# A change to a kernel

A Trainium2 kernel in raw Bass. Each change is traced through the code before it is run; then its result is given, and at the end why.

## The inputs

From the reference program:

~~~python
kernel_name = 'mk_decoder_preln_d1_seqx_r4_24f6f0'
~~~

The reference program's inputs, by name, type and shape:

~~~text
x: float32 [2, 1024, 256]
ctx_1024: float32 [2, 77, 256]
L0_attn_qkv_w: float32 [256, 768]
L0_attn_qkv_b: float32 [768]
L0_attn_out_w: float32 [256, 256]
L0_attn_out_b: float32 [256]
L0_attn_g_attn: float32 [256]
L0_attn_b_attn: float32 [256]
L0_attn_g1: float32 [256]
L0_attn_b1: float32 [256]
L0_attn_g2: float32 [256]
L0_attn_b2: float32 [256]
L0_attn_w_ctx: float32 [256, 256]
L0_attn_w_x: float32 [256, 256]
L0_attn_b_inl: float32 [256]
L0_attn_ff_w1: float32 [256, 1024]
L0_attn_ff_b1: float32 [1024]
L0_attn_ff_w2: float32 [1024, 256]
L0_attn_ff_b2: float32 [256]
L0_xattn_Wq: float32 [256, 256]
L0_xattn_bq: float32 [256]
L0_xattn_Wk: float32 [256, 256]
L0_xattn_bk: float32 [256]
L0_xattn_Wv: float32 [256, 256]
L0_xattn_bv: float32 [256]
L0_xattn_Wo: float32 [256, 256]
L0_xattn_bo: float32 [256]
L0_ffn_W_in: float32 [2040, 256]
L0_ffn_b_in: float32 [2040]
L0_ffn_W_out: float32 [256, 2040]
~~~

## The kernel

This version passes the check below. Parts that the changes do not touch are left out, as marked.

~~~python
from contextlib import ExitStack
import concourse.bass as bass
from concourse import mybir
F32 = mybir.dt.float32
F32R = mybir.dt.float32r
BF16 = mybir.dt.bfloat16
ALU = mybir.AluOpType
ACT = mybir.ActivationFunctionType
AX_X = mybir.AxisListType.X
P = 128
BATCH, SEQ, D = 2, 1024, 256
TOK = BATCH * SEQ
KT = D // P
CH = 512
NCH = TOK // CH
TPC = CH // P
HEADS, HD = 16, 16
CTX = 77
CTXP = 78
FF = 1024
FT = FF // P
# ... lines 22 to 28 left out
XQUADS = BATCH * KT * 2
XROWS = 3 * 2 * HD
CK = BATCH * CTXP
# ... lines 32 to 42 left out
QUADS = HT // 4
ITS = KT * BATCH
def layer(nc, a, out_t):
# ... lines 46 to 51 left out
    with ctx:
# ... lines 53 to 58 left out
        def sem(name):
            return ctx.enter_context(nc.semaphore(name))
# ... lines 61 to 76 left out
        stage = sb("stage", [P, QUADS, SEQ])
# ... lines 78 to 86 left out
        def v_(name, i=0, rows=P):
            at = VEC[name][0] + i
            return vec[0:rows, at:at + 1]
# ... lines 90 to 110 left out
        kbd = sb("kbd", [P, P // HD, KT * CK], F32R)
        wx4 = sb("wx4", [P, KT, 4 * D])
        sel = sb("sel", [P, 2 * P], BF16)
        xk2 = sb("xk2", [P, 2, KT, 4, CK], F32R)
        xvq = sb("xvq", [P, BATCH, KT * P // HD, 32])
        xsums = sb("xsums", [P, BATCH * KT, SEQ // HD])
        xrecip = sb("xrecip", [P, BATCH * KT, SEQ // HD])
# ... lines 118 to 124 left out
        xq2 = sb("xq2", [P, 3, 2, SEQ], F32R, s_xq2)
        s_xq2.close()
        early = sb("early", [P, 2, SEQ])
        ctx_t = early[:, 0, 0:KT * CK].rearrange("p (k n) -> p k n", k=KT)
        xk_hi = early[:, 0, KT * CK:2 * KT * CK].rearrange("p (k n) -> p k n", k=KT)
# ... lines 130 to 136 left out
        nrm_hi = sb("nrm_hi", [P, NCH, KT, CH])
# ... lines 138 to 143 left out
        xq_b[0] = sb("xq_b0", [P, 2, KT, SEQ], F32, s_late)
# ... lines 145 to 154 left out
        xq_b[1] = sb("xq_b1", [P, 2, KT, SEQ], F32, s_late)
        quot_b = [sb(f"quot_b{b}", [P, 2, KT, SEQ], F32, s_late) for b in range(BATCH)]
# ... lines 157 to 160 left out
        hid, hid_lo = with_low("hid", [P, FT, CH])
        hid_hi = sb("hid_hi", [P, FT, CH])
        wff, wff_lo = with_low("wff", [P, KT * FF + FT * D])
        wff_hi = sb("wff_hi", [P, KT * FF + FT * D])
        tree_hi = sb("tree_hi", [P, 2, KT, CH])
        xk_raw = stage[:].rearrange("p h n -> p (h n)")[:, 0:KT * 4 * CK]\
            .rearrange("p (m s n) -> p m s n", m=KT, s=4)
        x_in = [sem(f"x_in{c}") for c in range(NCH)]
        c_in, w_in3, w_out3, w_late, x0_in, out_st = [
            sem(n) for n in ("c_in", "w_in3", "w_out3", "w_late", "x0_in", "out_st")]
        passed = sem("passed")
        zeros_set, ones_set = sem("zeros_set"), sem("ones_set")
        wt_bias_in = sem("wt_bias_in")
        consts, wx01_ready = sem("consts"), sem("wx01_ready")
        class Norm:
            total, mean, d_ready, sq, sqs, var, sd, rs, bc = [
                sem(f"ln_{s}") for s in ("total", "mean", "d_ready", "sq", "sqs", "var", "sd", "rs", "bc")]
            def __init__(self, at, src, ready, per, d, bank, signals, gain=None, plus=0,
# ... lines 179 to 181 left out
                self.at = at * NCH
                self.out, self.scaled, self.hi = [sem(f"ln{at + 1}_{n}") if n in signals else None
                                                  for n in ("out", "scaled", "hi")]
            def square(self, c):
                return self.scratch[:, :, c % 2 * CH:(c % 2 + 1) * CH]
            def sum_of(self, what, c):
                return self.scratch[:, what, (2 + c % 2) * CH:(3 + c % 2) * CH]
        res1, res2, res4, res5 = sem("res1"), sem("res2"), sem("res4"), sem("res5")
# ... lines 190 to 192 left out
        ln4 = Norm(3, res, res4, 2, nrm, lambda c: 6 + c % 2, ("out",), plus=2)
        ln5 = Norm(4, res, res5, 2, nrm, lambda c: (7, 5, 3, 3)[c], ("out", "scaled", "hi"))
        rs2, r1sq, v2, sd2, xl_ready, b1_set = [
            sem(n) for n in ("rs2", "r1sq", "v2", "sd2", "xl_ready", "b1_set")]
        qk_ps, qk_hi, qk_free, v_ps, v_done = [sem(n) for n in ("qk_ps", "qk_hi", "qk_free", "v_ps", "v_done")]
        qk_st = [sem(f"qk_st{half}") for half in range(2)]
        xq_ps, xq_hi_s, xq_free, xk_ps, xk_hi_s, xk_free, xv_ps, xv_done = [
            sem(n) for n in ("xq_ps", "xq_hi_s", "xq_free", "xk_ps", "xk_hi_s", "xk_free", "xv_ps", "xv_done")]
        xk_in, xkeys = sem("xk_in"), sem("xkeys")
# ... lines 202 to 208 stand in the diff
            sem(n) for n in ("y_ready", "z_ps", "u_ready", "lag_ready", "c_ps", "c_ready", "z_set")]
        wff_in, wff_h, wff_l, ff1_ps, gelu, hid_h, hid_l, ff2_ps, x0_added = [sem(n) for n in (
            "wff_in", "wff_h", "wff_l", "ff1_ps", "gelu", "hid_h", "hid_l", "ff2_ps", "x0_added")]
        xattn_ready, xo_ps = sem("xattn_ready"), sem("xo_ps")
        lg_ps, silu_ready, dec_ready, cnt_ps, msk_ready, msk_h, msk_l, out_ps, tree_out, wt_h, wt_l = [
            sem(n) for n in ("lg_ps", "silu_ready", "dec_ready", "cnt_ps", "msk_ready", "msk_h", "msk_l", "out_ps",
                             "tree_out", "wt_h", "wt_l")]
        wt_in = [sem(f"wt_in{i}") for i in range(2)]
        class Attention:
            def __init__(self, name, steps, units, lead, causal, keys, width, scratch, bufs, recip_qd):
# ... lines 219 to 223 left out
                self.ld1, self.ld2, self.mrow, self.o_st, self.stage_free = [[sem(f"{name}_{s}{qd}") for qd in range(QUADS)]
                                                           for s in ("ld1", "ld2", "mrow", "o_st", "stage_free")]
                (self.s1_ps, self.s1_free, self.mx, self.mx_ps, self.neg, self.st_ps,
                 self.prob_ready, self.prob_masked, self.vq_ready, self.pv_ps, self.o_done,
                 self.sums_in, self.rec, self.rec_st, self.rec_free, self.den_in, self.num, self.num_last) = [
                    sem(f"{name}_{s}") if causal or s not in ("mx", "prob_masked") else None for s in (
# ... lines 230 to 233 left out
                self.late = {n: sem(f"{name}_{n}_late") for n in self.late_from}
# ... lines 235 to 259 left out
        self_steps = [(c, kt, max(0, (kt - TPC * c) * P), kt >= TPC * c, kt == 0, kt == TPC * (c + 1) - 1)
                      for c in range(SEQ // CH) for kt in range(TPC * (c + 1))]
        self_units = [(kt, i, kt * P, CH, i == kt) for i in range(SEQ // P) for kt in range(i + 1)]
        SA = Attention("sa", self_steps, self_units, 8, True, P, SEQ, (q3, k3, o3, r3),
                       (q1, k1, q2, k2, vq, prob, sums, recip, den, nrm), 0)
        def skewed(*stages, chunks=NCH):
            for step in range(chunks + max(lag for _, lag in stages)):
                for stage, lag in stages:
                    if 0 <= step - lag < chunks:
                        stage(step - lag)
        def cols_of(c):
            return slice(c * CH, (c + 1) * CH)
# ... lines 272 to 277 left out
        class Step:
            def __init__(self, g):
                self.g, self.chunk, self.tree, self.buf = g, g // TREES, g % TREES, g % 2
                self.at = slice(self.chunk * CH, (self.chunk + 1) * CH)
# ... lines 282 to 287 left out
        STEPS = TREES * NCH
        by_batch = [range(b * NCH // BATCH, (b + 1) * NCH // BATCH) for b in range(BATCH)]
        def qk_bank(c, m):
            return bank(5 + (4 * c + m) % 3 if c in by_batch[0] else m)
        UNITS = 2 * NCH
# ... lines 293 to 304 left out
        def cross(n):
            return n // 4, n // 2 % 2, n % 2
# ... lines 307 to 310 left out
        def slot_of(n, i):
            if n == 0:
                return i if i < 8 else 9
            return 8 if (n, i) == (1, 0) else 9 * n + i
# ... lines 315 to 318 left out
        def q_loaded(n):
            return 16 * sum(q_parts(e) + 1 for e in range(n % 3, n + 1, 3))
# ... lines 321 to 348 left out
        def store_parts(sp, out3, part_hi, part_lo, m_of, half, at, done, r_lo):
            for r in range(3):
                part = part_lo if r == r_lo else part_hi
                sp.dma_start(out3[:, r, :, at], part[:, half, m_of, :]).then_inc(done, 16)
        def store_out(eng, A, it, qd):
            eng.wait_ge(A.o_done, 2 * (2 * it + qd) + 3)
            eng.sem_inc(passed, 1)
            eng.dma_start(A.o3[bass.ds(it, 1), 4 * qd:4 * qd + 4].rearrange("o h s d n -> (o h s d) n"),
                          stage[:, qd, :]).then_inc(A.o_st[qd], 16)
# ... lines 358 to 385 left out
        def _(sp):
# ... lines 387 to 398 left out
            def load_first(A, it, qd):
# ... lines 400 to 403 left out
                sp.dma_start(A.q1[0:4 * HD, qd, :].bitcast(F32),
                             A.q3[4 * qd:4 * qd + 4, 0, :, bass.ds(it * SEQ, SEQ)].rearrange("h d t -> d h t"))\
                    .then_inc(A.ld1[qd], 16)
                if A.causal:
                    for h in range(4):
                        sp.dma_start(A.k1[h:4 * HD:4, qd, h, :].bitcast(F32),
                                     k3[4 * qd + h, 0, :, bass.ds(it * SEQ, SEQ)]).then_inc(A.ld1[qd], 16)
            def load_second(A, it, qd):
# ... lines 412 to 415 left out
                at = bass.ds(it * SEQ, SEQ)
# ... lines 417 to 428 left out
            def attention(A, stored, per, store):
# ... lines 430 to 438 left out
                for half in range(2):
                    sp.wait_ge(stored[half], (NCH // 2 + 1) * per)
# ... lines 441 to 458 left out
            sp.wait_ge(attn_ready, NCH)
# ... lines 460 to 465 left out
            for r in range(3):
                for pair in range(4):
                    rows = slice(32 * pair, 32 * pair + 32)
                    sp.dma_start(xk_raw[32 * r:32 * r + 32, :, pair, :], (xk_lo if r == 1 else xk_hi)[rows])\
                        .then_inc(xk_in, 16)
            def load_q(n, at):
                b, m, qd = cross(n)
                for r in range(3):
                    for p in range(2):
                        rows = slice(64 * qd + 32 * p, 64 * qd + 32 * p + 32)
                        sp.dma_start(xq2[32 * r:32 * r + 32, n % 3, p, at].bitcast(F32),
                                     xq_b[b][rows, 1 if r == 2 else 0, m, at]).then_inc(xq2_in[n % 3], 16)
            def load_neg(n):
                sp.wait_ge(xmx_free, slot_of(n, 8) + 1)
                sp.dma_start(xq2[XROWS:XROWS + 2, n % 3, :, :].bitcast(F32), neg_max[:, n % 2, :].bitcast(F32))\
                    .then_inc(xq2_in[n % 3], 16)
            def load_tree(t):
                if t >= 2:
                    sp.wait_ge(wt_in[t % 2], 16 * (t // 2))
                sp.dma_start(raw_of(t), a["wt"][t]).then_inc(wt_in[t % 2], 16)
            sp.wait_ge(xkeys, 2)
            sp.wait_ge(xk_in, 16 * 12)
            for c in range(2):
# ... lines 489 to 513 stand in the diff
            sp.wait_ge(xo_ps, 2 * KT)
            for t in (6, 7):
                load_tree(t)
            for c in range(NCH):
                sp.wait_ge(tree_out, c + 2)
                sp.dma_start(out_t[:, :, c * CH:(c + 1) * CH], res[:, :, c * CH:(c + 1) * CH]).then_inc(out_st, 16)
            sp.wait_ge(out_st, 16 * NCH)
        @block.gpsimd
        def _(pool):
            def preset_keys(k1, k2, nth):
                pool.memset(k1[:].bitcast(F32), 0.0)
                pool.memset(k2[:].bitcast(F32), 0.0).then_inc(zeros_set, 1)
                pool.wait_ge(zeros_set, 3 * nth - 2)
                pool.memset(k2[2 * R2:2 * R2 + 2].bitcast(F32), 1.0).then_inc(ones_set, 1)
                pool.wait_ge(ones_set, 3 * nth - 2)
                for j in range(2):
                    row = k2[2 * R2:2 * R2 + 2, :, :, j, :].rearrange("r b p n -> r (b p) n")
                    pool.tensor_scalar(row, row.bitcast(F32), ident[2 * R2:2 * R2 + 2, 2 * R2 + j:2 * R2 + j + 1],
                                       None, ALU.mult).then_inc(ones_set, 1)
                pool.wait_ge(ones_set, 3 * nth)
            def preset_rest(q1, q2, vq, sums, nth, prob=None):
# ... lines 535 to 538 left out
                pool.memset(sums[:], 1.0).then_inc(zeros_set, 1)
                pool.wait_ge(zeros_set, 3 * nth - 1)
                pool.memset(q2[2 * R2:P].bitcast(F32), 0.0).then_inc(zeros_set, 1)
                pool.wait_ge(zeros_set, 3 * nth)
# ... lines 543 to 549 left out
            def attention(A, vals, ready):
                def copy_values(it, qd):
                    pool.wait_ge(A.pv_ps, 2 * (2 * it + qd) + 2)
                    src = vals[:, bass.ds(it, 1), :, 64 * qd:64 * qd + 64].rearrange("p o t (h d) -> p (o t) h d", h=4)
                    pool.tensor_copy(A.vq[0:A.keys, qd, :, :, 0:HD], src).then_inc(A.vq_ready, 1)
# ... lines 555 to 573 left out
            pool.wait_ge(attn_ready, NCH)
            pool.tensor_scalar(wx01[:], w3[:, :, 2 * D:3 * D], DT * DT, None, ALU.mult).then_inc(wx01_ready, 1)
            pool.memset(xvq[:], 1.0).then_inc(zeros_set, 1)
            pool.wait_ge(zeros_set, 4)
            pool.memset(xk_raw[XROWS:XROWS + 2], 1.0).then_inc(zeros_set, 1)
            pool.wait_ge(zeros_set, 5)
            pool.wait_ge(w_late, 16 * 4)
            pool.tensor_copy(sel[:], sel_f).then_inc(xkeys, 1)
            def split_weights(i):
                pool.wait_ge(wt_in[i % 2], 16 * (i // 2) + 16)
                pool.tensor_copy(rounded(hi_of(i)), raw_of(i)).then_inc(wt_h, 1)
                pool.wait_ge(wt_h, i + 1)
                pool.tensor_tensor(rounded(lo_of(i)), raw_of(i), hi_of(i), ALU.subtract).then_inc(wt_l, 1)
            pool.wait_ge(x0_in, 16)
            for c in range(NCH):
                pool.wait_ge(ln3.d_ready, 2 * (ln3.at + c) + 2)
# ... lines 590 to 618 stand in the diff
                pool.dma_start(xr3[i].rearrange("h (s n) -> (h s) n", s=HD), xrecip[:, i, :]).then_inc(xrec_st, 16)
                pool.wait_ge(xrec_st, 16 * i + 16)
# ... lines 621 to 633 stand in the diff
        def _(act):
            for t, n in ((vec[:], "vec"), (ident[:], "ident"), (caus_f[:], "causal"), (mean_w[:], "mean_w")):
                act.dma_start(t, a[n]).then_inc(c_in, 16)
            act.dma_start(vbias[:], a["vbias"]).then_inc(w_in3, 16)
            act.wait_ge(c_in, 64)
            def square(L):
                def chunk(c):
                    act.wait_ge(L.d_ready, 2 * (L.at + c) + 2)
                    if L.at + c >= 2:
                        act.wait_ge(L.sqs, L.at + c - 1)
                    act.activation(L.square(c), L.d[:, :, cols_of(c)], ACT.Square).then_inc(L.sq, 1)
                return chunk
            def deviation(L):
                def chunk(c):
                    act.wait_ge(L.var, L.at + c + 1)
                    if L.at + c >= 2:
                        act.wait_ge(L.rs, L.at + c - 1)
                    act.activation(sd[:, c % 2, 0, :], bank(L.bank(c), TPC), ACT.Sqrt, bias=v_("eps"))\
                        .then_inc(L.sd, 1)
                return chunk
            def second_deviation(c):
                act.wait_ge(v2, c + 1)
                act.activation(sd[:, c % 2, 1, :], sd[:, c % 2, 1, :], ACT.Sqrt, bias=v_("eps")).then_inc(sd2, 1)
            def first_bias(c):
                for k in range(KT):
                    act.wait_ge(ln1.scaled, 2 * c + k + 1)
                    act.activation(nrm[:, k, cols_of(c)], nrm[:, k, cols_of(c)], ACT.Identity, bias=v_("b_attn", k))\
                        .then_inc(ln1.out, 1)
            def qk_high(c):
                act.wait_ge(qk_st[c % 2], 16 * 12 * (c // 2) + 16 * 12)
                for m in range(4):
                    act.wait_ge(qk_ps, 4 * c + m + 1)
                    act.activation(part_hi[:, c % 2, m, :].bitcast(F32R), qk_bank(c, m), ACT.Identity,
                                   bias=v_("bqk", m)).then_inc(qk_hi, 1)
            for half in range(2):
                act.sem_inc(qk_st[half], 16 * 12)
            skewed((first_bias, 5), (second_deviation, 3), (deviation(ln1), 2), (square(ln1), 1))
            for c in range(NCH):
                qk_high(c)
            def attention(A):
# ... lines 674 to 691 left out
                def read_out(it, qd, c):
# ... lines 693 to 695 left out
                    act.activation(stage[:, qd, c * CH:(c + 1) * CH], bank(4), ACT.Copy).then_inc(A.o_done, 1)
# ... lines 697 to 701 left out
            for half in range(2):
                act.wait_ge(qk_st[half], 16 * 12 * (NCH // 2 + 1))
            attention(SA)
            def attention_out(c):
                for m in range(KT):
                    act.wait_ge(op_ps, 2 * c + m + 1)
                    act.activation(attn_o[:, m, cols_of(c)], bank(2 * (c % 2) + m), ACT.Identity, bias=v_("bo", m))\
# ... lines 709 to 715 left out
            def context_term(c):
                act.wait_ge(c_ps, 2 * c + 2)
                act.wait_ge(res1, c + 1)
                for m in range(KT):
                    act.activation(attn_o[:, m, cols_of(c)], bank(2 * c + m), ACT.Identity, bias=v_("binl", m))\
                        .then_inc(c_ready, 1)
            skewed((first_state, 5), (context_term, 6), (deviation(ln2), 3), (square(ln2), 2), (attention_out, 0))
            def drive(n, u):
                act.wait_ge(z_ps, UNITS * n + 2 * (u // 2) + 2)
                if n > 0:
                    act.wait_ge(lag_ready, UNITS * (n - 1) + u + 1)
                if n == 0:
                    act.activation(state(n + 1)[:, u % 2, unit_at(u)], bank(u), ACT.Tanh, bias=v_("binl", u % 2))\
# ... lines 729 to 731 left out
            def set_context(n, u):
                act.wait_ge(u_ready, UNITS * n + u + 1)
                act.activation(bank(u), attn_o[:, u % 2, unit_at(u)], ACT.Copy).then_inc(z_set, 1)
            for n in range(NITER):
                for c in range(NCH):
# ... lines 737 to 741 left out
                    if n == NITER - 1 and c == 2:
                        square(ln3)(0)
# ... lines 744 to 747 left out
            def third_high(c):
                for k in range(KT):
                    act.wait_ge(ln3.scaled, 2 * c + k + 1)
                    act.activation(rounded(nrm_hi[:, c, k, :]), nrm[:, k, cols_of(c)], ACT.Identity,
                                   bias=v_("b2", k)).then_inc(ln3.hi, 1)
            def context_keys():
                for m in range(KT):
                    act.wait_ge(xk_ps, m + 1)
                    act.activation(xk_hi[:, m, :].bitcast(F32R), bank(4 + m, BATCH * CTXP), ACT.Identity,
                                   bias=v_("xbk", m)).then_inc(xk_hi_s, 1)
            deviation(ln3)(0)
            square(ln3)(1)
            third_high(0)
            deviation(ln3)(1)
# ... lines 762 to 765 left out
            def xq_high(c, m):
                act.wait_ge(xq_ps, 2 * c + m + 1)
                act.wait_ge(x0_added, 2 * NCH)
                act.activation(rounded(xq_part(c, m, 0)), bank(xq_bank(c)), ACT.Identity, bias=v_("xbq", m))\
                    .then_inc(xq_hi_s, 1)
            for c in range(NCH):
                norm, nc = norm_beside(c)
                for m in range(FT + 1):
                    if m < FT:
                        act.wait_ge(ff1_ps, FT * c + m + 1)
                        if m == 0:
                            act.wait_ge(ff2_ps, c + 1)
                        act.activation(hid[:, m, :], bank(ff1_bank(m)), ACT.Gelu, bias=v_("ffb1", m)).then_inc(gelu, 1)
                    if m > 0:
                        act.wait_ge(gelu, FT * c + m + 4)
                        act.activation(rounded(hid_hi[:, m - 1, :]), hid[:, m - 1, :], ACT.Copy).then_inc(hid_h, 1)
                    if m == 3:
                        square(norm)(nc)
                    if m == 5 and c == 3:
                        xq_high(1, 0)
                deviation(norm)(nc)
# ... lines 787 to 791 left out
                if c == 0:
                    third_high(2)
                    square(ln3)(3)
                    deviation(ln3)(3)
                    third_high(3)
            def cross_exp(g):
                for p in range(2):
                    act.wait_ge(xst_ps, 2 * g + p + 1)
                    if g >= 2:
                        act.wait_ge(xpv_ps, g - 1)
                    act.activation(xprob[0:CTX, g % 2, p, :, :], psum[0:CTX, 2 * p:2 * p + 2, :], ACT.Exp, scale=SCALE)\
                        .then_inc(xprob_ready, 1)
            def cross_out(g):
# ... lines 805 to 811 stand in the diff
                cross_exp(g)
                if g > 0:
                    cross_out(g - 1)
                if g == 0:
                    xq_high(2, 1)
                if g == 1:
                    square(ln4)(3)
                if g == 2:
# ... lines 820 to 830 stand in the diff
                if c >= 2:
                    act.wait_ge(lg_ps, TREES * (c - 1))
                act.activation(rounded(tree_hi[:, c % 2]), nrm[:, :, cols_of(c)], ACT.Copy).then_inc(ln5.hi, 1)
            tree_high(0)
            tree_high(1)
# ... lines 836 to 849 left out
            def last_norm(g):
                if g == 6:
                    square(ln5)(2)
                if g == 7:
                    deviation(ln5)(2)
                if g == 9:
                    tree_high(2)
                    square(ln5)(3)
                if g == 10:
                    deviation(ln5)(3)
# ... lines 860 to 863 left out
        def _(dve):
# ... lines 865 to 880 left out
            def total_squares(L):
                def chunk(c):
                    dve.wait_ge(L.sq, L.at + c + 1)
                    if L.at + c >= 2:
                        dve.wait_ge(L.var, L.at + c - 1)
                    dve.tensor_tensor(L.sum_of(1, c), L.square(c)[:, 0], L.square(c)[:, 1], ALU.add).then_inc(L.sqs, 1)
                return chunk
# ... lines 888 to 894 left out
            def scale(L):
                def chunk(c):
                    dve.wait_ge(L.bc, L.at + c + 1)
                    for k in range(KT):
                        at, r = nrm[:, k, cols_of(c)], bank(L.bank(c))
                        if L.gain:
                            dve.scalar_tensor_tensor(at, at, v_(L.gain, k), r, ALU.mult, ALU.mult).then_inc(L.scaled, 1)
                        else:
                            dve.tensor_tensor(at, at, r, ALU.mult).then_inc(L.out, 1)
                return chunk
            dve.wait_ge(c_in, 64)
            dve.tensor_scalar(b1_scaled[:], vec[:, VEC["b1"][0]:VEC["b1"][0] + KT], 1 / (DT * DT), None, ALU.mult)\
                .then_inc(b1_set, 1)
            def invert_first(c):
# ... lines 909 to 914 left out
                dve.tensor_tensor(r2, r, r, ALU.mult).then_inc(r1sq, 1)
                dve.wait_ge(r1sq, c + 1)
                dve.tensor_tensor(sd[:, c % 2, 1, :], r2, bank(ln1.bank(c), TPC), ALU.mult).then_inc(v2, 1)
# ... lines 918 to 920 left out
            def scale_twice(c):
                dve.wait_ge(ln1.bc, c + 1)
                for k in range(KT):
                    at = res[:, k, cols_of(c)]
                    dve.tensor_tensor(at, at, bank(ln1.bank(c)), ALU.mult).then_inc(rs2, 1)
                dve.wait_ge(rs2, 2 * c + 2)
                for k in range(KT):
                    dve.scalar_tensor_tensor(nrm[:, k, cols_of(c)], res[:, k, cols_of(c)], v_("g_attn", k), bank(4),
                                             ALU.mult, ALU.mult).then_inc(ln1.scaled, 1)
# ... lines 930 to 950 left out
            def attention(A, ready, beside=None):
# ... lines 952 to 977 left out
                def negate(it, qd):
# ... lines 979 to 981 left out
                    dve.tensor_scalar(neg_max[:, qd, :], psum[0:32, 7, 0:P], -1.0, None, ALU.mult).then_inc(A.neg, 1)
# ... lines 983 to 1016 left out
                def normalize(c):
# ... lines 1018 to 1030 left out
                    dve.tensor_tensor(num, num, den, ALU.mult).then_inc(ready, 1)
# ... lines 1032 to 1045 left out
            def add_state(c):
                for m in range(KT):
                    dve.wait_ge(y_ready, UNITS * NITER + 2 * c + m + 1)
                    at = res[:, m, cols_of(c)]
                    dve.scalar_tensor_tensor(at, nrm[:, m, cols_of(c)], DT * DT, at, ALU.mult, ALU.add).then_inc(res2, 1)
# ... lines 1051 to 1055 left out
            def advance(n, u):
                now, nxt = state(n)[:, u % 2, unit_at(u)], state(n + 1)[:, u % 2, unit_at(u)]
                dve.wait_ge(u_ready, UNITS * n + u + 1)
                if n == 0:
                    dve.scalar_tensor_tensor(nxt, now, 1 - DT * DT, nxt, ALU.mult, ALU.add).then_inc(y_ready, 1)
                else:
                    dve.wait_ge(lag_ready, UNITS * (n - 1) + u + 1)
                    dve.scalar_tensor_tensor(nxt, lag[:, u % 2, unit_at(u)], DT - 1, nxt, ALU.mult, ALU.add)\
                        .then_inc(y_ready, 1)
            def look_back(n, u):
                dve.wait_ge(y_ready, UNITS * (n + 1) + u + 1)
                dve.scalar_tensor_tensor(lag[:, u % 2, unit_at(u)], state(n + 1)[:, u % 2, unit_at(u)],
                                         -(2 - DT - DT * DT) / (1 - DT), state(n)[:, u % 2, unit_at(u)],
                                         ALU.mult, ALU.add).then_inc(lag_ready, 1)
# ... lines 1070 to 1073 left out
            def context_values():
                for m in range(KT):
                    dve.wait_ge(xk_hi_s, m + 1)
                    dve.scalar_tensor_tensor(xk_lo[:, m, :].bitcast(F32R), bank(4 + m, BATCH * CTXP), v_("xbk", m),
                                             xk_hi[:, m, :], ALU.add, ALU.subtract).then_inc(xk_free, 1)
                for b in range(BATCH):
                    dve.wait_ge(xv_ps, b + 1)
                    dve.wait_ge(zeros_set, 4)
                    dve.tensor_tensor(xvq[0:CTX, b, :, 0:HD], bank(6 + b, D)[0:CTX].rearrange("p (h d) -> p h d", d=HD),
                                      xvbias[0:CTX, :].rearrange("p (h d) -> p h d", d=HD), ALU.add).then_inc(xv_done, 1)
# ... lines 1084 to 1092 left out
            for c in range(NCH):
                if c == 2:
                    center(ln3)(0)
                if c == 3:
                    total_squares(ln3)(0)
# ... lines 1098 to 1105 left out
            total_squares(ln3)(1)
# ... lines 1107 to 1112 left out
            dve.sem_inc(res4, 2)
            def xq_low(c, m):
                dve.wait_ge(xq_hi_s, 2 * c + m + 1)
                dve.scalar_tensor_tensor(rounded(xq_part(c, m, 1)), bank(xq_bank(c)), v_("xbq", m),
                                         xq_part(c, m, 0), ALU.add, ALU.subtract).then_inc(xq_free, 1)
            def cross_max(n, i):
                at = slot_of(n, i)
                dve.wait_ge(xmx_ps, at + 1)
                dve.tensor_reduce(xrow_max[:, n % 2, :].rearrange("q (j p i) -> q p j i", j=2, p=2)[:, :, :, i],
                                  bank(slot_bank(at), 4 * CTXP).rearrange("q (p j k) -> q p j k", p=2, j=2),
                                  AX_X, ALU.max).then_inc(xmx_free, 1)
            def cross_neg(n):
                at = slot_of(n, 8)
                dve.wait_ge(xmx_ps, at + 1)
                if n >= 2:
                    dve.wait_ge(xq2_in[(n - 2) % 3], q_loaded(n - 2))
                dve.tensor_scalar(neg_max[:, n % 2, :], bank(slot_bank(at), P)[0:32], -1.0, None, ALU.mult)\
                    .then_inc(xmx_free, 1)
            for c in range(NCH):
# ... lines 1132 to 1137 left out
                for m in range(FT):
                    dve.wait_ge(hid_h, FT * c + m + 1)
# ... lines 1140 to 1143 left out
                    if m == 4:
                        total_squares(norm)(nc)
# ... lines 1146 to 1154 left out
                if c == 0:
                    center(ln3)(3)
                    third_low(2)
                    for stage in (total_squares, invert, scale):
                        stage(ln3)(3)
# ... lines 1160 to 1162 left out
                if c == 3:
                    for i in range(8):
                        cross_max(0, i)
                    cross_max(1, 0)
                    cross_neg(0)
                    for i in range(1, 8):
                        cross_max(1, i)
                dve.wait_ge(ff2_ps, c + 2)
                dve.wait_ge(x0_added, 2 * c + 2)
                for m in range(KT):
                    at = res[:, m, cols_of(c)]
                    dve.scalar_tensor_tensor(at, bank(4 + m), v_("ffb2", m), at, ALU.add, ALU.add).then_inc(res4, 1)
            def add_cross(c, m):
                dve.wait_ge(xo_ps, 2 * c + m + 1)
                at = res[:, m, cols_of(c)]
# ... lines 1178 to 1188 stand in the diff
                dve.wait_ge(ln5.hi, c + 1)
                at = cols_of(c)
                dve.tensor_tensor(rounded(nrm_lo[:, :, at]), nrm[:, :, at], tree_hi[:, c % 2], ALU.subtract)\
                    .then_inc(ln5.scaled, 1)
            cross_neg(1)
            total(ln4)(3)
            xq_low(2, 0)
            for g in range(2 * XQUADS):
                n, s = g // 2, g % 2
                if s == 0 and 2 <= n + 1 < XQUADS:
                    cross_neg(n + 1)
                if g == 4:
                    scale(ln4)(3)
                if n + 2 < XQUADS:
                    for i in range(4 * s, 4 * s + 4):
                        cross_max(n + 2, i)
                if g == 0:
                    xq_low(2, 1)
                if g == 1:
                    center(ln4)(3)
                if g == 2:
                    total_squares(ln4)(3)
                if g == 3:
                    invert(ln4)(3)
                if g in (4, 5):
# ... lines 1214 to 1242 stand in the diff
                dve.wait_ge(lg_ps, st.g + 1)
                if st.g >= 2:
                    dve.wait_ge(cnt_ps, st.g - 1)
                dve.tensor_scalar(decide[:, st.buf, :], bank(logit_bank(st.g, 0)), wt_bias[:, st.tree, 0:1], 0.0,
                                  ALU.add, ALU.is_gt).then_inc(dec_ready, 1)
            def mask(st):
# ... lines 1249 to 1252 left out
                dve.scalar_tensor_tensor(masked[:, st.buf], psum[:, 4:6, :], 0.0, silu[:, st.buf],
                                         ALU.is_equal, ALU.mult).then_inc(msk_ready, 1)
# ... lines 1255 to 1262 left out
            def last_norm(g):
# ... lines 1264 to 1277 left out
                if g == 7:
                    total_squares(ln5)(2)
# ... lines 1280 to 1285 left out
                if g == 10:
                    total_squares(ln5)(3)
# ... lines 1288 to 1294 left out
        def _(pe):
# ... lines 1296 to 1301 left out
            def variance(L):
                def chunk(c):
                    pe.wait_ge(L.sqs, L.at + c + 1)
                    for t in range(TPC):
                        mm = pe.matmul(bank(L.bank(c))[:, t:t + 1], L.sum_of(1, c)[:, t * P:(t + 1) * P],
                                       mean_w[:, 0:1], start=True, stop=True)
                    mm.then_inc(L.var, 1)
                return chunk
# ... lines 1310 to 1342 left out
            def qk_beside(u):
# ... lines 1344 to 1347 left out
                if u == 33:
                    pe.wait_ge(qk_free, 3 + 4 * NCH)
# ... lines 1350 to 1442 left out
            pe.wait_ge(qk_free, 3 + 4 * NCH // BATCH)
            pe.wait_ge(consts, 1)
            attention(SA, qk_beside)
            def project(w, at, src, ready, per, done, bank_of, read):
                def chunk(c):
# ... lines 1448 to 1450 left out
                    for m in range(KT):
# ... lines 1452 to 1454 left out
                        mm.then_inc(done, 1)
                return chunk
            pe.wait_ge(w_out3, 48)
            def context_part(c):
# ... lines 1459 to 1462 left out
                for m in range(KT):
# ... lines 1464 to 1466 left out
                    mm.then_inc(c_ps, 1)
# ... lines 1468 to 1470 left out
            def xq_projection(c, m):
                pe.wait_ge(ln4.out, 2 * c + 2)
                pe.wait_ge(xq_free, 2 * c + m)
                for k in range(KT):
                    mm = pe.matmul(bank(xq_bank(c)), wx4[:, k, m * P:(m + 1) * P], nrm[:, k, cols_of(c)],
                                   start=k == 0, stop=k == 1)
                mm.then_inc(xq_ps, 1)
            def cross_unit(n, i):
                b, m, qd = cross(n)
                at = slot_of(n, i)
                pe.wait_ge(xkeys, 2)
                pe.wait_ge(xq_hi_s, 2 * (2 * b + i // 4) + m + 1)
                if at >= 2:
                    pe.wait_ge(xmx_free, at - 1)
                else:
                    pe.wait_ge(gelu, FT * NCH + 4)
                pe.matmul(bank(slot_bank(at), 4 * CTXP).rearrange("q (h k) -> q h k", h=4),
                          rounded(xq_b[b][:, 0, m, i * P:(i + 1) * P]),
                          kbd[:, 4 * qd:4 * qd + 4, m * CK + b * CTXP:m * CK + (b + 1) * CTXP],
                          start=True, stop=True).then_inc(xmx_ps, 1)
            def cross_turn(n):
                at = slot_of(n, 8)
                pe.wait_ge(xmx_free, max(at - 1, slot_of(n, 7) + 1))
                pe.transpose(bank(slot_bank(at), P)[0:32], xrow_max[:, n % 2, :], ident[:]).then_inc(xmx_ps, 1)
            def cross_scores(g, p):
# ... lines 1496 to 1504 left out
                mm.then_inc(xst_ps, 1)
            def cross_weigh(g):
# ... lines 1507 to 1509 left out
                if g > 0:
                    pe.wait_ge(xo_done, g)
# ... lines 1512 to 1523 left out
            def advance(n, c):
                pe.wait_ge(y_ready, UNITS * n + 2 * c + 2)
                if n == 0:
                    pe.wait_ge(c_ready, 2 * c + 2)
                else:
                    pe.wait_ge(z_set, UNITS * (n - 1) + 2 * c + 2)
# ... lines 1530 to 1534 left out
            for n in range(NITER):
                for c in range(NCH):
# ... lines 1537 to 1539 left out
            variance(ln3)(0)
            pe.wait_ge(w_late, 16 * 4)
            pe.wait_ge(u_ready, UNITS * NITER - 2)
# ... lines 1543 to 1548 left out
            variance(ln3)(1)
            pe.wait_ge(u_ready, UNITS * NITER)
# ... lines 1551 to 1556 left out
            def beside_last(k):
                if k in (2, 3):
                    for i in range(3 * k - 6, 3 * k - 3):
                        cross_unit(0, i)
                if k == 4:
                    cross_unit(0, 6)
                    cross_unit(0, 7)
                    cross_unit(1, 0)
                if k == 5:
                    cross_turn(0)
                if k in (5, 6, 7):
                    for i in {5: (1, 2), 6: (3, 4, 5), 7: (6, 7)}[k]:
                        cross_unit(1, i)
            pe.wait_ge(wff_l, NITER)
            for c in range(NCH):
                norm, nc = norm_beside(c)
                pe.wait_ge(ln3.out, 2 * c + 2)
                for m in range(FT):
                    pe.wait_ge(gelu, FT * c + m + 1)
                    if c == 0 and m == 3:
                        pe.wait_ge(ln3.scaled, 4)
                    for k in range(KT):
                        at = slice(k * FF + m * P, k * FF + (m + 1) * P)
                        mm = three(pe, bank(ff1_bank(m)), wff_hi[:, at], wff_lo[:, at], nrm_hi[:, c, k, :],
                                   nrm_lo[:, k, cols_of(c)], k == 0, k == KT - 1)
                    mm.then_inc(ff1_ps, 1)
                    if m == 3 and c == 3:
                        xq_projection(1, 0)
# ... lines 1585 to 1590 left out
                pe.wait_ge(res4, 2 * c + 2)
                for k in range(FT):
                    pe.wait_ge(hid_l, FT * c + k + 1)
                    for m in range(KT):
                        at = slice(KT * FF + k * D + m * P, KT * FF + k * D + (m + 1) * P)
                        mm = three(pe, bank(4 + m), wff_hi[:, at], wff_lo[:, at], hid_hi[:, k, :], hid_lo[:, k, :],
                                   k == 0, k == FT - 1)
                    if k == 0:
                        variance(norm)(nc)
                    if k == 1 and c == 3:
                        xq_projection(1, 1)
                    if k == 2:
                        spread_out(norm)(nc)
                    if c == 2 and k in (3, 5):
                        xq_projection(0, (k - 3) // 2)
                    if c == 3:
                        beside_last(k)
# ... lines 1608 to 1616 stand in the diff
                    pe.wait_ge(xq2_in[n % 3], q_loaded(n))
# ... lines 1618 to 1633 stand in the diff
                    pe.wait_ge(xq_free, 6)
                    mean(ln4)(3)
                if g == 2:
                    variance(ln4)(3)
                if g == 3:
# ... lines 1639 to 1662 stand in the diff
                if st.tree == 0:
                    pe.wait_ge(ln5.scaled, st.chunk + 1)
                if st.chunk == 0:
                    pe.wait_ge(wt_l, st.tree + 1)
                hi, lo = hi_of(st.tree), lo_of(st.tree)
# ... lines 1668 to 1675 left out
            def counts(st):
                pe.wait_ge(dec_ready, st.g + 1)
                if st.g == 0:
                    pe.wait_ge(xo_done, 2 * XQUADS)
# ... lines 1680 to 1698 left out
            def last_norm(g):
# ... lines 1700 to 1707 left out
                if g == 6:
                    pe.wait_ge(res5, 2 * NCH)
                    mean(ln5)(2)
                if g == 7:
                    variance(ln5)(2)
# ... lines 1713 to 1717 left out
                if g == 10:
                    variance(ln5)(3)
# ... lines 1720 to 1788 left out
~~~

## The check

Each version is built for the chip and then run in the instruction-level simulator with its race detector on. The run must end, and the outputs must be finite and agree with the reference within bounds. A version can fail by a data race, a semaphore race, a deadlock, NaN or inf, wrong values, a read of memory that it has not written, or a refusal by the build. The simulator fills memory that was never written with NaN and refuses most reads of bytes that still belong to an earlier tile.

## Change 1, to the kernel above

~~~diff
--- before.py
+++ after.py
@@ -202,7 +202,7 @@
         xmx_ps, xmx_free, xst_ps, xprob_ready, xpv_ps, xo_done = [
             sem(n) for n in ("xmx_ps", "xmx_free", "xst_ps", "xprob_ready", "xpv_ps", "xo_done")]
         xq2_in = [sem(f"xq2_in{i}") for i in range(3)]
-        xpack_in = [sem(f"xpack_in{i}") for i in range(2)]
+        xnum_in, xsum_in = [sem(f"xnum_in{i}") for i in range(2)], sem("xsum_in")
         xrec, xrec_st, xden_in = sem("xrec"), sem("xrec_st"), sem("xden_in")
         attn_ready, op_ps, ctx_ready = sem("attn_ready"), sem("op_ps"), sem("ctx_ready")
         y_ready, z_ps, u_ready, lag_ready, c_ps, c_ready, z_set = [
@@ -489,25 +489,36 @@
                 sp.wait_ge(xq_free, 2 * c + 1)
                 for n in range(2):
                     load_q(n, slice(c * CH, (c + 1) * CH))
+            def pack_values(n):
+                b, m, qd = cross(n)
+                sp.wait_ge(xo_done, 2 * n + 2)
+                for h in range(4):
+                    sp.dma_start(quot_b[b][64 * qd + HD * h:64 * qd + HD * h + HD, 0, m, :],
+                                 stage[32 * h:32 * h + HD, qd, :]).then_inc(xnum_in[qd], 16)
             load_neg(0)
-            load_neg(1)
-            for n in range(2, XQUADS):
-                b, m, qd = cross(n)
-                sp.wait_ge(xq_free, 2 * (2 * b + 1) + m + 1)
-                if n == 2:
-                    sp.wait_ge(ff1_ps, FT * NCH)
-                else:
-                    sp.wait_ge(xst_ps, 4 * (n - 2))
-                load_q(n, slice(0, SEQ))
+            for n in range(XQUADS):
+                if n + 1 < XQUADS:
+                    load_neg(n + 1)
+                if n + 2 < XQUADS:
+                    b, m, qd = cross(n + 2)
+                    sp.wait_ge(xq_free, 2 * (2 * b + 1) + m + 1)
+                    if n == 0:
+                        sp.wait_ge(ff1_ps, FT * NCH)
+                    else:
+                        sp.wait_ge(xst_ps, 4 * n)
+                    load_q(n + 2, slice(0, SEQ))
+                if n >= 1:
+                    pack_values(n - 1)
                 if n == 5:
                     sp.wait_ge(xq2_in[0], q_loaded(3))
-                    sp.wait_ge(xmx_ps, slot_of(3, 7) + 1)
                     load_tree(0)
+                if n == 6:
                     load_tree(1)
-                load_neg(n)
-            sp.wait_ge(xq2_in[1], q_loaded(7))
-            for t in (2, 3):
-                load_tree(t)
+                if n == 7:
+                    sp.wait_ge(xq2_in[1], q_loaded(7))
+                    load_tree(2)
+            pack_values(XQUADS - 1)
+            load_tree(3)
             sp.wait_ge(xpv_ps, 2 * XQUADS)
             for t in (4, 5):
                 load_tree(t)
@@ -590,29 +601,24 @@
                 for m in range(KT):
                     pool.tensor_tensor(res[:, m, cols_of(c)], res[:, m, cols_of(c)], x0[:, m, cols_of(c)], ALU.add)\
                         .then_inc(x0_added, 1)
-                if c == 1:
-                    pool.wait_ge(xk_hi_s, KT)
-                    pool.wait_ge(c_ps, UNITS)
-                    for h in range(P // HD):
-                        ins = pool.tensor_scalar(kbd[:, h, :].rearrange("p (k n) -> p k n", k=KT), xk_hi, v_("hmask", h),
-                                                 None, ALU.mult)
-                    ins.then_inc(zeros_set, 1)
-                    pool.wait_ge(xk_in, 16 * 12)
-                    pool.wait_ge(zeros_set, 6)
-                    for j in range(2):
-                        ins = pool.tensor_scalar(xk2[0:XROWS + 2, j].rearrange("p m s n -> p (m s) n"),
-                                                 xk_raw[0:XROWS + 2].rearrange("p m s n -> p (m s) n"),
-                                                 v_("jmask", j, XROWS + 2), None, ALU.mult)
-                    ins.then_inc(xkeys, 1)
-                    pool.wait_ge(xkeys, 2)
-            def pack_cross(n):
+            pool.wait_ge(xk_hi_s, KT)
+            pool.wait_ge(c_ps, UNITS)
+            for h in range(P // HD):
+                ins = pool.tensor_scalar(kbd[:, h, :].rearrange("p (k n) -> p k n", k=KT), xk_hi, v_("hmask", h),
+                                         None, ALU.mult)
+            ins.then_inc(zeros_set, 1)
+            pool.wait_ge(xk_in, 16 * 12)
+            pool.wait_ge(zeros_set, 6)
+            for j in range(2):
+                ins = pool.tensor_scalar(xk2[0:XROWS + 2, j].rearrange("p m s n -> p (m s) n"),
+                                         xk_raw[0:XROWS + 2].rearrange("p m s n -> p (m s) n"),
+                                         v_("jmask", j, XROWS + 2), None, ALU.mult)
+            ins.then_inc(xkeys, 1)
+            pool.wait_ge(xkeys, 2)
+            def pack_sums(n):
                 b, m, qd = cross(n)
-                done = xpack_in[n % 2]
                 pool.wait_ge(xo_done, 2 * n + 2)
-                pool.dma_start(xsums[64 * qd:64 * qd + 64, 2 * b + m, :], stage[HD:P:32, qd, :]).then_inc(done, 16)
-                for h in range(4):
-                    pool.dma_start(quot_b[b][64 * qd + HD * h:64 * qd + HD * h + HD, 0, m, :],
-                                   stage[32 * h:32 * h + HD, qd, :]).then_inc(done, 16)
+                pool.dma_start(xsums[64 * qd:64 * qd + 64, 2 * b + m, :], stage[HD:P:32, qd, :]).then_inc(xsum_in, 16)
             def spread_cross(i):
                 b, m = i // KT, i % KT
                 pool.wait_ge(xrec, i + 1)
@@ -621,13 +627,20 @@
                 pool.dma_start(quot_b[b][:, 1, m, :],
                                xr3[i].rearrange("h (u n) -> h u n", u=1).to_broadcast([HT, HD, SEQ]))\
                     .then_inc(xden_in, 16)
-            for n in range(XQUADS):
-                pack_cross(n)
+            for n in range(4):
+                pack_sums(n)
                 if n % 2 == 1:
                     spread_cross(n // 2)
-                if n in (5, 6):
-                    for t in ((0, 1) if n == 5 else (2, 3)):
-                        split_weights(t)
+            pack_sums(4)
+            pack_sums(5)
+            split_weights(0)
+            spread_cross(2)
+            pack_sums(6)
+            split_weights(1)
+            pack_sums(7)
+            for t in (2, 3):
+                split_weights(t)
+            spread_cross(3)
             for t in range(4, TREES):
                 split_weights(t)
         @block.scalar
@@ -805,7 +818,8 @@
                 n = g // 2
                 act.wait_ge(xpv_ps, g + 1)
                 if n >= 2 and g % 2 == 0:
-                    act.wait_ge(xpack_in[n % 2], 16 * 5 * (n // 2))
+                    act.wait_ge(xnum_in[n % 2], 16 * 4 * (n // 2))
+                    act.wait_ge(xsum_in, 16 * (n - 1))
                 act.activation(stage[:, n % 2, g % 2 * CH:(g % 2 + 1) * CH], bank(4), ACT.Copy).then_inc(xo_done, 1)
             xq_high(2, 0)
             for g in range(2 * XQUADS):
@@ -820,11 +834,10 @@
                     deviation(ln4)(3)
                 if g in (4, 5):
                     xq_high(3, g - 4)
-                if g == 14:
-                    square(ln5)(0)
+                if g in (13, 14):
+                    square(ln5)(g - 13)
+            deviation(ln5)(0)
             cross_out(2 * XQUADS - 1)
-            square(ln5)(1)
-            deviation(ln5)(0)
             deviation(ln5)(1)
             def tree_high(c):
                 act.wait_ge(ln5.out, 2 * c + 2)
@@ -1178,11 +1191,12 @@
                 dve.scalar_tensor_tensor(at, bank(xo_bank(c, m)), v_("xbo", m), at, ALU.add, ALU.add).then_inc(res5, 1)
             def invert_cross(i):
                 b, m = i // KT, i % KT
-                for qd in range(2):
-                    dve.wait_ge(xpack_in[qd], 16 * 5 * (i + 1))
+                dve.wait_ge(xsum_in, 16 * (2 * i + 2))
                 dve.reciprocal(xrecip[:, i, :], xsums[:, i, :]).then_inc(xrec, 1)
             def normalize_cross(c):
                 dve.wait_ge(xden_in, 16 * KT * (c // 2 + 1))
+                for qd in range(2):
+                    dve.wait_ge(xnum_in[qd], 16 * 4 * 2 * (c // 2 + 1))
                 num, den = [quot_b[c // 2][:, i, :, c % 2 * CH:(c % 2 + 1) * CH] for i in range(2)]
                 dve.tensor_tensor(num, num, den, ALU.mult).then_inc(xattn_ready, 1)
             def tree_low(c):
@@ -1214,29 +1228,30 @@
                     xq_low(3, g - 4)
                 if g in (6, 9, 14):
                     invert_cross({6: 0, 9: 1, 14: 2}[g])
-                if g == 12:
+                if g == 11:
                     normalize_cross(0)
                     add_cross(0, 0)
-                if g == 13:
+                if g == 12:
                     normalize_cross(1)
                     add_cross(0, 1)
                     total(ln5)(0)
                     add_cross(1, 0)
-                if g == 14:
+                if g == 13:
                     center(ln5)(0)
                     add_cross(1, 1)
                     total(ln5)(1)
-                if g == 15:
+                if g == 14:
                     total_squares(ln5)(0)
                     center(ln5)(1)
+                if g == 15:
+                    total_squares(ln5)(1)
             invert(ln5)(0)
-            total_squares(ln5)(1)
             scale(ln5)(0)
             tree_low(0)
             invert(ln5)(1)
             scale(ln5)(1)
+            invert_cross(3)
             tree_low(1)
-            invert_cross(3)
             dve.sem_inc(tree_out, 1)
             dve.wait_ge(wt_bias_in, 16)
             def decisions(st):
@@ -1608,9 +1623,8 @@
                     if c == 0 and k in (3, 5, 7):
                         (mean, variance, spread_out)[(k - 3) // 2](ln3)(3)
                 mm.then_inc(ff2_ps, 1)
-            pe.wait_ge(res4, 2 * NCH + 2)
+            xq_projection(2, 0)
             cross_turn(1)
-            xq_projection(2, 0)
             for g in range(2 * XQUADS):
                 n, s = g // 2, g % 2
                 if s == 0:
@@ -1618,16 +1632,17 @@
                     if 2 <= n + 1 < XQUADS:
                         cross_turn(n + 1)
                 cross_scores(g, 0)
+                if g == 0:
+                    pe.wait_ge(res4, 2 * NCH + 2)
                 if n + 2 < XQUADS:
                     cross_unit(n + 2, 4 * s)
                 cross_scores(g, 1)
                 if n + 2 < XQUADS:
                     cross_unit(n + 2, 4 * s + 1)
-                    cross_unit(n + 2, 4 * s + 2)
                 if g > 0:
                     cross_weigh(g - 1)
                 if n + 2 < XQUADS:
-                    cross_unit(n + 2, 4 * s + 3)
+                    cross_unit(n + 2, 4 * s + 2)
                 if g == 0:
                     xq_projection(2, 1)
                 if g == 1:
@@ -1639,24 +1654,27 @@
                     spread_out(ln4)(3)
                 if g in (4, 5):
                     xq_projection(3, g - 4)
-                if g == 12:
+                if n + 2 < XQUADS:
+                    cross_unit(n + 2, 4 * s + 3)
+                if g == 11:
                     pe.wait_ge(xq_free, 8)
                     cross_project(0, 0)
-                if g == 13:
+                if g == 12:
                     pe.wait_ge(xmx_free, slot_of(XQUADS - 1, 8) + 1)
                     cross_project(0, 1)
                     cross_project(1, 0)
-                if g == 14:
+                if g == 13:
                     mean(ln5)(0)
                     pe.wait_ge(res5, 2)
                     cross_project(1, 1)
-                if g == 15:
+                if g == 14:
                     variance(ln5)(0)
                     pe.wait_ge(res5, 3)
                     mean(ln5)(1)
+                if g == 15:
+                    variance(ln5)(1)
             cross_weigh(2 * XQUADS - 1)
             spread_out(ln5)(0)
-            variance(ln5)(1)
             spread_out(ln5)(1)
             pe.wait_ge(xkeys, 1)
             def logits(st):
~~~

### Trace

1. The hunks in order.
 - `xpack_in` (two semaphores) becomes `xnum_in[0..1]` plus a single `xsum_in`.
 - SP gains `pack_values(n)`, with 4 DMAs from `stage` to `quot_b[b][..., 0, m, :]`. The load loop is re-timed, and `load_tree(0..3)` are spread out.
 - Pool moves the `kbd`/`xk2` build after the `x0` loop. `pack_cross` shrinks to `pack_sums` (one DMA), and `split_weights` is interleaved differently.
 - ScalarE's `cross_out` waits on `xnum_in` and `xsum_in`. `square(ln5)` and `deviation(ln5)(0)` move earlier.
 - VectorE's `invert_cross` waits on `xsum_in` and `normalize_cross` waits on `xnum_in`. The final steps move one `g` earlier, and `invert_cross(3)` moves before `tree_low(1)`.
 - TensorE moves the `res4` wait, one `cross_unit` per `g`, and the projections and ln5 work one `g` earlier.

2. Moved Pool block. Does anything in the `x0` loop need `xkeys` at 2? The loop waits on `ln3.d_ready` up to chunk 3. VectorE supplies that in its c == 0 trip through `center(ln3)(3)`. TensorE first waits for `xkeys` at 2 in `cross_unit`, at c == 3. The `zeros_set` count of 6 follows the same Pool order as before. This closes without a cycle.

3. `xnum_in` counts. Each `pack_values` adds 64 to `xnum_in[qd]`, where qd = n % 2.
 - `cross_out` at n = 2 waits for 64 on index 0, which is pack 0. Pack 2 waits for `xo_done` at 6, which comes after `cross_out(5)` and therefore after that wait.
 - At n = 4 the wait is for 128, from packs 0 and 2. Pack 4 needs `xo_done` at 10, again after the wait.
 - At n = 7 the wait is for 192 on index 1, from packs 1, 3 and 5. Pack 7 needs 16.
 - `normalize_cross(0)` wants 128 on both indices. Pack 4 on index 0 follows `cross_out(8)`, which already waited for 128. Pack 5 on index 1 follows `cross_out(10)`, which did the same.
 
 No wait here has a foreign increment available to it.

4. Can SP stall ScalarE?
 - Pack 0 sits in SP trip 1, after `load_neg(2)` (`xmx_free` 27, from `cross_neg(2)` at g = 2) and `xst_ps` at 4. ScalarE needs it in `cross_out(4)`, at its own g = 5.
 - Pack 1 in trip 2 needs `load_neg(3)` (g = 4), `xq_free` at 7 (g = 4) and `xst_ps` at 8. It is needed at g = 7.
 - Pack 2 in trip 3 needs `cross_neg(4)` (g = 6) and is needed at g = 9.
 - Pack 5 in trip 6 needs `cross_neg(7)` (g = 12) and is needed at g = 15.
 
 Each wait is satisfied by an earlier `g`, so no cycle appears.

5. ln5 one `g` earlier. `square(ln5)(0)` at ScalarE g = 13 needs `center(ln5)(0)` at VectorE g = 13, hence `mean(ln5)(0)` at TensorE g = 13. That follows `cross_weigh(12)`, which needs `xo_done` at 12, from `cross_out(11)` at ScalarE g = 12. `square(ln5)(1)` at g = 14 works the same way through `cross_weigh(13)` and `xo_done` at 13. `deviation(ln5)(0)` needs `variance(ln5)(0)` at g = 14. There is no deadlock.

6. `xsum_in` against `invert_cross`.
 - i = 0 waits for 32. Sums 2 is issued only after `spread_cross(0)`, which waits for `xrec` at 1, behind that wait.
 - i = 1 waits for 64, and `spread_cross(1)` fences sums 4.
 - i = 2 waits for 96, and `spread_cross(2)` precedes `pack_sums(6)`.
 - i = 3 waits for the full 128.
 
 These waits each take every increment issued so far.

7. `xsum_in` against `cross_out`. The new line is `act.wait_ge(xsum_in, 16 * (n - 1))`.
 - For n = 2 it waits for 16 and means sums 0 alone, the reader of `stage[:, 0]`.
 - Pool issues sums 0 at `xo_done` 2 and sums 1 at `xo_done` 4, with no completion wait between them.
 - `xo_done` reaches 4 through `cross_out(3)`. That precedes the wait, which heads `cross_out(4)`.
 - So sums 1 can be issued and can increment before or during the wait for 16. Which increments meet it?

8. Is an order supplied elsewhere? The first fence on the `xsum_in` DMAs is `invert_cross(0)`, waiting for 32 at VectorE g = 6, with `spread_cross(0)` after sums 1. Neither stands between sums 0 and sums 1. The `xnum_in` wait beside it covers SP's DMAs only. The Trainium skill's DMA page states that DMAs on one queue are not ordered in completion. It also says that two in-flight DMAs sharing a semaphore can satisfy a wait meant for the first. The wait for 16 can therefore pass on a mixture from sums 0 and sums 1, while sums 0 still reads `stage[16:128:32, 0, :]`.

9. Other trips.
 - n = 3 waits for 32, with sums 2 fenced by `spread_cross(0)`, so it is sound.
 - n = 4 waits for 48. Sums 0 and 1 are fenced, but sums 2 and 3 may both be in flight, since sums 3 needs `xo_done` at 8, reached just before this wait.
 - n = 6 waits for 80, with sums 4 and 5 unfenced.
 - n = 5 and n = 7 take 64 and 96 in full and are sound.
 
 The fault repeats for every even n. The removed form, `xpack_in[n % 2]`, kept neighbouring packs on separate semaphores. `load_tree` likewise uses parity semaphores and waits for tree t - 2's load before reusing one.

10. Tree loads. The dropped wait `xmx_ps >= slot_of(3, 7) + 1` is 35. `load_neg(6)` now precedes `load_tree(0)` and waits for `xmx_free` at 63, which includes it. `split_weights(0)` now runs before `spread_cross(2)`. Whether `hi_of(0)` overlaps something still being read is in left-out lines.

11. PSUM timing. `xq_projection(2, 0)` and `cross_turn(1)` now run before the `res4` wait for 10, which guards the FF output in banks 4 and 5. `xq_bank` and `slot_bank` are left out, so this stays open. `cross_project(0, 0)` moves to g = 11 with its `xq_free` wait of 8. `cross_project(0, 1)` at g = 12 keeps its wait for 72, which `cross_neg(7)` supplies at g = 12.

12. Weighing. The deadlock checks close, and the bank questions rest on unseen lines. The printed fault is the shared `xsum_in`. ScalarE's wait for 16 in `cross_out(4)` can be met by increments of either of two unordered DMAs, and the same holds at 48 and 80. It is present in the ordering whatever the timing. The forecast is a semaphore race, with a data race on `stage` as its consequence. The remaining doubt is whether the detector treats DMAs of one Pool queue as ordered.

Verdict before the run: it fails with a semaphore race (chance of passing: 30 in 100).

### Result

The version deadlocked.

~~~text
DeadlockException: Deadlock detected!
simulate(): machine quiescent with 22 timeline(s) still parked — deadlock:
  Core 0: PE waits for DVE, DVE waits for PE.
  The program has branches, so an instruction said to be still to come may never run.
  Core 0: PE is stuck at I-7729 (Matmult, kernel.py:1321): ln_sqs (Sem120) is 15 and must be >= 16. DVE I-4141 (TensorTensor, kernel.py:899) would add 1, but comes 2 instructions after I-4138, where DVE is stuck; 4 more instructions would add to it.
  Core 0: DVE is stuck at I-4138 (TensorReduce, kernel.py:1134): xmx_ps (Sem162) is 30 and must be >= 31. PE I-7736 (Matmult, kernel.py:1502) would add 1, but comes 5 instructions after I-7729, where PE is stuck; 41 more instructions would add to it.
  Core 0: PL is stuck at I-1011 (DMACopy, kernel.py:621): xo_done (Sem167) is 2 and must be >= 4. ACT I-2351 (Activation, kernel.py:823) would add 1, but comes 8 instructions after I-2342, where ACT is stuck; 13 more instructions would add to it.
  Core 0: SP is stuck at I-481 (DMACopy, kernel.py:480): xmx_free (Sem163
~~~

## Trying a fix

The message shows TensorE in `variance(ln4)(3)` needing `ln_sqs` at 12 + 3 + 1 = 16, and VectorE in `cross_max(3, 3)`: `slot_of(3, 3)` is 30, hence `xmx_ps` 31. VectorE at g = 2 runs that maximum before `total_squares(ln4)(3)`. The change put `cross_unit(n + 2, 4 * s + 3)` after the `ln4` steps, so `cross_unit(3, 3)` follows `variance(ln4)(3)`. Each engine waits for the other. At g = 3 `spread_out(ln4)(3)` likely closes the same cycle with `invert(ln4)(3)`. Pool's `xo_done` wait is a consequence; the SP line is cut. The unit must precede both steps; placing it before `if g == 2:` keeps it after `mean(ln4)(3)`. The separate `xsum_in` fault of steps 7 to 9 is mended by counting whole pairs of sums.

~~~diff
--- before.py
+++ after.py
@@ -820,5 +820,5 @@
                 if n >= 2 and g % 2 == 0:
                     act.wait_ge(xnum_in[n % 2], 16 * 4 * (n // 2))
-                    act.wait_ge(xsum_in, 16 * (n - 1))
+                    act.wait_ge(xsum_in, 16 * 2 * (n // 2))
                 act.activation(stage[:, n % 2, g % 2 * CH:(g % 2 + 1) * CH], bank(4), ACT.Copy).then_inc(xo_done, 1)
             xq_high(2, 0)
@@ -1649,4 +1649,6 @@
                     pe.wait_ge(xq_free, 6)
                     mean(ln4)(3)
+                if n + 2 < XQUADS:
+                    cross_unit(n + 2, 4 * s + 3)
                 if g == 2:
                     variance(ln4)(3)
@@ -1655,6 +1657,4 @@
                 if g in (4, 5):
                     xq_projection(3, g - 4)
-                if n + 2 < XQUADS:
-                    cross_unit(n + 2, 4 * s + 3)
                 if g == 11:
                     pe.wait_ge(xq_free, 8)
~~~

With the fourth unit ahead of `variance(ln4)(3)` and `spread_out(ln4)(3)`, VectorE can finish its maxima and then supply both steps. The `xsum_in` waits become 32, 64 and 96; all counted sums can already be issued, and later sums are ordered after the wait or the counted increments. The ln5 chain closes on recount. The remaining risk is a hidden race on PSUM banks, or on tree buffers whose layout is left out. Chance of passing: 72 in 100.

The patched version passed the check.

The pass confirms that moving the unit ends the deadlock; the `xsum_in` edit was tested by no run alone, and the patched version was not run on a chip. "The unit must precede both steps" holds only while `cross_max(3, 3)` precedes `total_squares(ln4)(3)`. The `spread_out(ln4)(3)` reading rests on left-out lines. The patch gives up the unit's later place at g = 2 to 5, and `cross_out(4)` now awaits sums 1 too.

## Why change 1 failed

Each engine's stream is in order, so a wait can be met only by work that stands before the other engine's own stuck wait. This rests on the code and on the Trainium skill's TensorE page, which gives VectorE a strict FIFO and keeps matmuls in program order; a chip would hang too (not run). Before the change, all four units of a trip stood ahead of its ln4 steps.

The trace in hindsight. No step visited the move of `cross_unit(n + 2, 4 * s + 3)` past `variance(ln4)(3)`. Step 1 mentioned "one `cross_unit` per `g`" and nothing followed it up; the phrase is also short, since `cross_unit(n + 2, 4 * s + 2)` moves too, past `cross_weigh(g - 1)`. Step 4's "no cycle appears" assumed that each g completes on TensorE and VectorE. Step 5 checked only ln5, so its closing "There is no deadlock" does not hold for the version. Step 12's "The deadlock checks close" was therefore false, and its forecast of a semaphore race was not what the run reported.

Printed lines were enough, but g = 2 had to be traced by hand. At g = 0 and 1 the same move causes no stall, because `xq_low(2, 0)` and `total(ln4)(3)` precede VectorE's loop and `xq_low(2, 1)` comes at g = 0.

The shared `xsum_in` of steps 7 to 9 is a real ambiguity: the increment of sums 1 is ordered neither after the wait for 16 nor after the increments of sums 0. The failing run never got there, since Pool was parked before issuing sums 1, so no run showed it as a fault. In the patched version the even waits count whole pairs of sums, which removes it.

To carry over. When a produce step is moved later past a wait on its consumer engine, list both engines' order, across loop trips and with their conditional work, and check that neither the consumer nor an engine that it waits for awaits the moved product before supplying that wait.
